# A change to a kernel

A Trainium2 kernel in raw Bass. Each change is traced through the code before it is run; then its result is given, and at the end why.

## The inputs

From the reference program:

~~~python
kernel_name = 'mk_xattn_ffn_d4_seqx_r8_f832e8'
~~~

The reference program's inputs, by name, type and shape:

~~~text
x: float32 [8, 256, 128]
ctx_768: float32 [8, 512, 96]
L0_xattn_Wq: float32 [128, 128]
L0_xattn_bq: float32 [128]
L0_xattn_Wk: float32 [96, 128]
L0_xattn_bk: float32 [128]
L0_xattn_Wv: float32 [96, 128]
L0_xattn_bv: float32 [128]
L0_xattn_Wo: float32 [128, 128]
L0_xattn_bo: float32 [128]
L0_xattn_ln_gamma: float32 [128]
L0_xattn_ln_beta: float32 [128]
L0_ffn_ln_g: float32 [128]
L0_ffn_ln_b: float32 [128]
L0_ffn_rW: float32 [128, 8]
L0_ffn_rb: float32 [8]
L0_ffn_W1: float32 [8, 128, 256]
L0_ffn_b1: float32 [8, 256]
L0_ffn_W2: float32 [8, 256, 128]
L0_ffn_b2: float32 [8, 128]
L1_xattn_W_d2v: float32 [128, 96]
L1_xattn_b_d2v: float32 [128]
L1_xattn_W_img: float32 [128, 128]
L1_xattn_b_img: float32 [128]
L1_xattn_W_txt: float32 [128, 128]
L1_xattn_b_txt: float32 [128]
L1_xattn_W_att0: float32 [64, 128]
L1_xattn_b_att0: float32 [64]
L1_xattn_W_att1: float32 [64, 128]
L1_xattn_b_att1: float32 [64]
L1_xattn_W_f1: float32 [512, 256]
L1_xattn_b_f1: float32 [512]
L1_xattn_W_f2: float32 [128, 512]
L1_xattn_b_f2: float32 [128]
L1_ffn_ln_g: float32 [128]
L1_ffn_ln_b: float32 [128]
L1_ffn_attn_w: float32 [128, 128]
L1_ffn_attn_b: float32 [128]
L1_ffn_gate_w: float32 [128, 8]
L1_ffn_w1: float32 [8, 128, 512]
L1_ffn_b1: float32 [8, 512]
L1_ffn_w2: float32 [8, 512, 128]
L1_ffn_b2: float32 [8, 128]
L1_ffn_next_w: float32 [128, 128]
L1_ffn_next_b: float32 [128]
L2_xattn_Wq: float32 [128, 512]
L2_xattn_Wk: float32 [96, 512]
L2_xattn_Wv: float32 [96, 512]
L2_xattn_Wo: float32 [512, 128]
L2_xattn_bo: float32 [128]
L2_ffn_W_Q: float32 [128, 128]
L2_ffn_W_K: float32 [128, 128]
L2_ffn_W_O: float32 [128, 128]
L2_ffn_W_inv: float32 [128, 128]
L2_ffn_V_fwd: float32 [8, 128, 64]
L2_ffn_W_fwd: float32 [8, 128, 64]
L2_ffn_U_fwd: float32 [8, 128, 64]
L2_ffn_b_fwd: float32 [8, 128]
L2_ffn_V_inv: float32 [8, 128, 64]
L2_ffn_W_inv_exp: float32 [8, 128, 64]
L2_ffn_U_inv: float32 [8, 128, 64]
L2_ffn_b_inv: float32 [8, 128]
L2_ffn_router_w1: float32 [128, 128]
L2_ffn_router_b1: float32 [128]
L2_ffn_router_w2: float32 [8, 128]
L2_ffn_router_b2: float32 [8]
L2_ffn_alpha_bi: float32 []
L2_ffn_expert_bias: float32 [8]
L3_xattn_Wq: float32 [128, 1024]
L3_xattn_Wk: float32 [96, 1024]
L3_xattn_Wv: float32 [96, 1024]
L3_xattn_Wo: float32 [1024, 128]
L3_xattn_bo: float32 [128]
L3_ffn_Wr: float32 [128, 8]
L3_ffn_br: float32 [8]
L3_ffn_W1: float32 [8, 128, 128]
L3_ffn_b1: float32 [8, 128]
L3_ffn_W2: float32 [8, 128, 128]
L3_ffn_b2: float32 [8, 128]
~~~

## The kernel

This version passes the check below. Parts that the changes do not touch are left out, as marked.

~~~python
from collections import namedtuple
from contextlib import ExitStack
import concourse.bass as bass
import numpy as np
from concourse import mybir
F32 = mybir.dt.float32
F32R = mybir.dt.float32r
BF16 = mybir.dt.bfloat16
I32 = mybir.dt.int32
ALU = mybir.AluOpType
ACT = mybir.ActivationFunctionType
AX = mybir.AxisListType
P = 128
B, T, D = 8, 256, 128
S, DC = 512, 96
N = B * T
TILES = N // P
TPB = T // P
KT = S // P
EPS = 1e-5
# ... lines 21 to 26 left out
C_SEL = C_INVN + TPB
# ... lines 28 to 42 left out
    def __init__(self, engine, sem, per_turn=0):
        self.engine, self.sem, self.per_turn = engine, sem, per_turn
# ... lines 45 to 67 left out
    def sems(self, names):
        return namedtuple("Semaphores", names)(*[self.sem(n) for n in names])
# ... lines 70 to 82 left out
    for first, end in runs:
        e.sem_clear(range(first, end))
def wait(e, sem, count):
    if not isinstance(count, int) or count > 0:
        e.wait_ge(sem, count)
def keep_busy(e, g, out, times):
    for _ in range(times):
        e.matmul(out[:, 0:P], g.ident, g.ident, start=True, stop=True)
# ... lines 91 to 100 left out
        self.g, self.tiles, self.twice = g, tiles, twice
# ... lines 102 to 104 left out
        self.stats = s.sb("ln_stats", [P, tiles, 6])
        self.mv = s.sb("ln_mean_var", [P, tiles, 2])
        self.held = s.sb("ln_held", [P, 1])
        self.var = s.sb("ln_var_eps", [P, tiles])
# ... lines 109 to 112 left out
        self.var_ready = s.sem("var_ready")
        self.rstd_ready = s.sem("rstd_ready")
# ... lines 115 to 137 left out
    def gpsimd(self, e, b):
        for n in range(self.norms):
            e.wait_ge(self.var_ready, self.norms * b + n + 1)
            e.tensor_tensor(self.rstd[:, :], self.var[:, :], self.g.neg_half[:, 0:self.tiles],
                            ALU.pow).then_inc(self.rstd_ready, 1)
    def tensor(self, e, b, out):
        e.wait_ge(self.z_ready, self.tiles * (b + 1))
        for i in range(self.tiles):
            last = e.transpose(out[:, i * P:(i + 1) * P], self.z[:, i, :], self.g.ident)
        last.then_inc(self.z_turned, 1)
class Ahead:
    def __init__(self, s, g, tiles, name="ahead", homes=None):
        self.g, self.tiles = g, tiles
        self.stats = s.sb(f"{name}_stats", [P, tiles, 6])
        self.mv = s.sb(f"{name}_mean_var", [P, tiles, 2])
        self.var = s.sb(f"{name}_var_eps", [P, tiles])
# ... lines 154 to 161 left out
        self.x_counted = s.sem(f"{name}_x_counted")
        self.neg_mean_ready = s.sem(f"{name}_neg_mean_ready")
        self.shift_ready = s.sem(f"{name}_shift_ready")
        self.var_ready = s.sem(f"{name}_var_ready")
        self.rstd_ready = s.sem(f"{name}_rstd_ready")
        self.z_ready = s.sem(f"{name}_z_ready")
        self.z_turned = s.sem(f"{name}_z_turned")
        self.z_kept = s.sem(f"{name}_z_kept")
        self.z_lo_ready = s.sem(f"{name}_z_lo_ready")
    def statistics(self, e, n, x, updated=None, count=0):
        if updated is not None:
            e.wait_ge(updated, count)
            e.memset(self.held[:, :], 0.0)
        for i in range(self.tiles):
            e.bn_stats(self.stats[:, i, :], x[i]).then_inc(self.x_counted, 1)
        e.wait_ge(self.x_counted, 2 * self.tiles * n + self.tiles)
        e.memset(self.held[:, :], 0.0)
        for i in range(self.tiles):
            e.bn_aggr(self.mv[:, i, :], self.stats[:, i, :]).then_inc(self.x_counted, 1)
        e.wait_ge(self.x_counted, 2 * self.tiles * n + 2 * self.tiles)
        e.tensor_scalar(self.var[:, :], self.mv[:, :, 1], EPS, None, ALU.add).then_inc(self.var_ready, 1)
    def gpsimd(self, e, n):
        e.wait_ge(self.var_ready, n + 1)
        e.tensor_tensor(self.rstd[:, :], self.var[:, :], self.g.neg_half[:, 0:self.tiles], ALU.pow).then_inc(self.rstd_ready, 1)
    def apply(self, e, n, x):
        e.wait_ge(self.rstd_ready, n + 1)
        for i in range(self.tiles):
            e.tensor_scalar(self.z[i], x[i], self.mv[:, i, 0:1], self.rstd[:, i:i + 1], ALU.subtract,
                            ALU.mult).then_inc(self.z_ready, 1)
    def negate_mean(self, e, n):
        e.tensor_scalar(self.neg_mean[:, :], self.mv[:, :, 0], -1.0, None, ALU.mult).then_inc(self.neg_mean_ready, 1)
    def shifts(self, e, n):
        e.wait_ge(self.neg_mean_ready, n + 1)
        e.wait_ge(self.rstd_ready, n + 1)
        e.tensor_tensor(self.shift[:, :], self.neg_mean[:, :], self.rstd[:, :], ALU.mult).then_inc(self.shift_ready, 1)
    def apply_scalar(self, e, n, x, tiles=None):
        e.wait_ge(self.shift_ready, n + 1)
        for i in tiles or range(self.tiles):
            e.activation(self.z[i], x[i], ACT.Identity, scale=self.rstd[:, i:i + 1],
                         bias=self.shift[:, i:i + 1]).then_inc(self.z_ready, 1)
    def tensor(self, e, n, out):
        e.wait_ge(self.z_ready, self.tiles * (n + 1))
        for i in range(self.tiles):
            last = e.transpose(out[:, i * P:(i + 1) * P], self.z[i], self.g.ident)
        last.then_inc(self.z_turned, 1)
# ... lines 207 to 237 left out
def l0_attention(nc, g, a):
    HEADS, HD = 16, 8
    GROUPS, GH = 4, 4
    STEPS = GROUPS * KT
    STACK = 4 * D
    with ExitStack() as ctx:
        s = Scope(nc, ctx, "l0a")
        front = Front(s, g)
        PARTS = 4
# ... lines 247 to 286 left out
        oT = s.sb("oT", [P, T])
        y, stats, mv, yvar, yrstd = g.l0_y.y, g.l0_y.stats, g.l0_y.mv, g.l0_y.var, g.l0_y.rstd
# ... lines 289 to 343 left out
        def _(e):
# ... lines 345 to 395 left out
            def update(b):
                per_batch = lambda ap: bcast(ap.unsqueeze(1), [P, TPB, D])
                xs = g.x[:, bass.ds(TPB * b, TPB), :]
                e.wait_ge(m.y_ready, TPB * b + TPB)
                e.tensor_tensor(y[:, :, :], y[:, :, :], per_batch(g.l0_gamma[:, :]), ALU.mult).then_inc(m.x_updated, 1)
                e.wait_ge(m.x_updated, 3 * b + 1)
                e.tensor_tensor(y[:, :, :], y[:, :, :], per_batch(g.l0_beta[:, :]), ALU.add).then_inc(m.x_updated, 1)
                e.wait_ge(m.x_updated, 3 * b + 2)
                e.tensor_tensor(xs, xs, y[:, :, :], ALU.add).then_inc(m.x_updated, 1)
# ... lines 405 to 419 left out
            def turn(b):
                before, after, after_that = parts(b)
# ... lines 422 to 468 left out
        def _(e):
            last_item = [None, None]
            def bank(n, kind, b, i=0):
                before = last_item[n % 2]
# ... lines 473 to 596 left out
            def between(b, n):
                before, after, after_that = parts(b)
# ... lines 599 to 622 left out
            def turn(b):
                before, after, _ = parts(b)
# ... lines 625 to 676 left out
        def _(e):
# ... lines 678 to 716 left out
            def turn(b):
                before, after, _ = parts(b)
# ... lines 719 to 746 left out
        def _(e):
# ... lines 748 to 886 left out
            def turn(b):
                before, after, after_that = parts(b)
# ... lines 889 to 978 left out
        self.stats = s.sb("y_stats", [P, TPB, 6])
        self.mv = s.sb("y_mean_var", [P, TPB, 2])
        self.var = s.sb("y_var", [P, TPB])
        self.rstd = s.sb("y_rstd", [P, TPB])
class FirstChunk:
    TILES = 4
    def __init__(self, s):
        CT = self.TILES
        self.w1_hi, self.w1_lo = s.sb("w1_hi", [P, E, 256], F32R), s.sb("w1_lo", [P, E, 256], F32R)
        self.stats = s.sb("stats", [P, CT, 6])
        self.mv = s.sb("mean_var", [P, CT, 2])
        self.var = s.sb("var_eps", [P, 2 * CT])
# ... lines 991 to 1013 left out
def l0_ffn(nc, g, a):
    HF = 256
    FT = HF // P
    CT = 4
# ... lines 1018 to 1033 left out
    with ExitStack() as ctx:
        s = Scope(nc, ctx, "l0f")
        first = g.l0_first
# ... lines 1037 to 1039 left out
        stats, mv, var, rstd, neg_mean = first.stats, first.mv, first.var, first.rstd, first.neg_mean
# ... lines 1041 to 1095 left out
        def _(e):
# ... lines 1097 to 1120 left out
            def end_attention():
                last = g.l0_y
                per_batch = lambda ap: bcast(ap.unsqueeze(1), [P, TPB, D])
                xs = g.x[:, TILES - TPB:TILES, :]
# ... lines 1125 to 1333 left out
        def _(e):
# ... lines 1335 to 1364 left out
            def base(c):
                wait(e, m.base_ready, 2 * c)
                wait(e, m.z_ready, CT * c)
                for t in range(CT):
                    xs = g.x[:, CT * c + t, :]
# ... lines 1370 to 1469 left out
        def _(e):
# ... lines 1471 to 1493 left out
            def statistics(c):
                if c == CHUNKS - 1:
                    e.wait_ge(m.last_updated, 3)
                for t in range(CT):
                    steps.add(e.bn_stats(stats[:, t, :], g.x[:, CT * c + t, :]))
                steps.settle()
                wait(e, m.z_ready, CT * (c - 1))
                for t in range(CT):
                    steps.add(e.bn_aggr(mv[:, t, :], stats[:, t, :]))
                steps.settle()
                wait(e, m.rstd_ready, c - 1)
                e.tensor_scalar(var[:, 0:CT], mv[:, :, 1], 1.0 + EPS, EPS * EPS, ALU.mult, ALU.add).then_inc(m.var_ready, 1)
                e.tensor_scalar(var[:, CT:2 * CT], mv[:, :, 1], EPS, None, ALU.add).then_inc(m.var_ready, 1)
                wait(e, m.base_ready, 2 * (c - 1))
                e.tensor_scalar(neg_mean[:, :], mv[:, :, 0], -1.0, None, ALU.mult).then_inc(m.neg_mean_ready, 1)
            def apply(c):
                e.wait_ge(m.rstd_ready, c)
                if c > 1:
                    e.wait_ge(m.aux_filled, aux_filled(c - 1, "z"))
                for t in range(CT):
                    e.tensor_scalar(z[:, t, :], g.x[:, CT * c + t, :], mv[:, t, 0:1], rstd[:, t:t + 1], ALU.subtract,
                                    ALU.mult).then_inc(m.z_ready, 1)
# ... lines 1516 to 1558 left out
            def finish(c):
                e.wait_ge(m.y_added, CT * E * (c + 1))
                e.wait_ge(m.x_based, CT * (c + 1))
                xs = g.x[:, CT * c:CT * (c + 1), :]
                e.tensor_tensor(xs, xs, acc[c % 2][:, :, :], ALU.add).then_inc(m.x_updated, 1)
            def add_last_to_x():
# ... lines 1565 to 1567 left out
                xs = g.x[:, CT * c:CT * (c + 1), :]
# ... lines 1569 to 1571 left out
                for t in range(CT):
                    xs = g.x[:, CT * c + t, :]
# ... lines 1574 to 1588 left out
            def scale_out(i, step, n):
                at = QW.index(n)
# ... lines 1591 to 1824 left out
class LastExperts:
    K = 2
    EARLY = B - 1
    def __init__(self, s, g, a):
        K = self.K
# ... lines 1830 to 1842 left out
    def w2(self, b, k):
        at = (b % 2 * self.K + k) * D
# ... lines 1845 to 1847 left out
    def load(self, sp, b):
        choice, at = (self.early, b) if b < self.EARLY else (self.final, 0)
        first, second = self.a["L3_ffn_W1"], self.a["L3_ffn_W2"]
        sp.wait_ge(choice.index_ready, 1)
        xs = [sp.value_load(choice.index_of(at, k), min_val=0, max_val=E - 1) for k in range(self.K)]
# ... lines 1853 to 1903 left out
    def gpsimd_bias(self, e, b):
        e.wait_ge(self.m.b2_kept, 1 if b < 4 else 2 if b < self.EARLY else 3)
        xs = self.x_of(b)
        e.tensor_tensor(xs, xs, bcast(self.b2[:, b, :].unsqueeze(1), [P, TPB, D]), ALU.add).then_inc(self.m.xe_biased, 1)
    def vector_update(self, e, b, src):
        e.wait_ge(self.m.xe_biased, b + 1)
        e.wait_ge(self.m.oe_ready, b + 1)
        xs = self.x_of(b)
        e.scalar_tensor_tensor(out=xs, in0=src[:, 0:T].rearrange("p (i d) -> p i d", d=D), scalar=1.0 / self.K, in1=xs,
                               op0=ALU.mult, op1=ALU.add).then_inc(self.m.xe_updated, 1)
def wide_attention(nc, g, name, HEADS, wq, wk, wv, wo, bo, last_tiles, last_tokens, a=None):
    HD = 64
    SCALE = HD ** -0.5
    C = HEADS // 2
    UNITS = 4
    AHEAD = 2
    (wq_hi, wq_lo), (wk_hi, wk_lo), (wv_hi, wv_lo) = wq, wk, wv
    z_hi, z_lo = g.z_hi, g.z_lo
    with ExitStack() as scope:
# ... lines 1923 to 1937 left out
        oT = g.arena[:, 2 * UNITS * S:2 * UNITS * S + C * T].rearrange("p (c t) -> p c t", t=T)
        ahead = Ahead(s, g, TPB)
# ... lines 1940 to 1965 left out
        def tiles_of(b):
            return [g.x[:, bass.ds(TPB * b + i, 1), :].squeeze(1) for i in range(TPB)]
# ... lines 1968 to 1986 left out
        def _(e):
# ... lines 1988 to 1997 left out
            def turn(b, side, more):
                xs = g.x[:, bass.ds(TPB * b, TPB), :]
# ... lines 2000 to 2035 left out
        def _(e):
            def project_q(b, c, side):
                n = C * b + c
                pair, tokens = slice(c * P, (c + 1) * P), bass.ds(b * T, T)
                wait(e, m.q_lo_ready, n)
                e.matmul(tps[0][:, 0:T], wq_hi[:, pair], z_hi[:, tokens], start=True, stop=False)
                e.matmul(tps[0][:, 0:T], wq_lo[:, pair], z_hi[:, tokens], start=False, stop=False)
                e.matmul(tps[0][:, 0:T], wq_hi[:, pair], z_lo[:, tokens], start=False, stop=True).then_inc(m.q_projected, 1)
            def project_k(b, c, side):
                n = C * b + c
                pair = slice(c * P, (c + 1) * P)
                wait(e, m.k_lo_ready, n)
                if c == 0:
                    e.wait_ge(m.c_lo_ready, b + 1)
                e.matmul(tps[1][:, :], wk_hi[:, pair], c_hi[side % SIDES][:, :], start=True, stop=False)
                e.matmul(tps[1][:, :], wk_lo[:, pair], c_hi[side % SIDES][:, :], start=False, stop=False)
                e.matmul(tps[1][:, :], wk_hi[:, pair], c_lo[side % SIDES][:, :], start=False, stop=True).then_inc(m.k_projected, 1)
            def project_v(b, c, side, out=None):
                out = work[1] if out is None else out
                half = slice(c // KT * 512, (c // KT + 1) * 512)
# ... lines 2056 to 2060 left out
                e.matmul(out[:, :], c_lo[side % SIDES][:, keys], wv_hi[:, half], start=False, stop=True).then_inc(m.v_projected, 1)
# ... lines 2062 to 2097 left out
            def weighted(b, c, side):
# ... lines 2099 to 2107 left out
                last.then_inc(m.o_ready, 1)
# ... lines 2109 to 2114 left out
            def join(b, i, out, pairs):
                e.wait_ge(m.o_kept, C * b + pairs.stop)
                for c in pairs:
                    last = e.matmul(out, oT[:, c, i * P:(i + 1) * P], wo[:, c, :], start=c == 0, stop=c == C - 1)
                return last
            def join_last(i, pairs):
                if i == 0 and pairs.start == 0:
                    e.wait_ge(m.q_lo_ready, C * B)
                    e.wait_ge(ahead.z_kept, B - 1)
# ... lines 2124 to 2129 left out
            def keep_warm(count):
                for i in range(count):
                    e.matmul(work[0][:, :], wq_hi[:, 0:P], z_hi[:, 0:512], start=True, stop=True)
            def turn(b, side, more):
                first = is_first(b)
                for c in range(C):
                    n = C * b + c
                    onward = c + AHEAD < C or more
                    on = (b, c + AHEAD, side) if c + AHEAD < C else (b + 1, c + AHEAD - C, 1 - side)
# ... lines 2139 to 2141 left out
                    if c == 0 and first:
                        scores(b, c)
                        project_q(0, 1, 0)
                        project_k(0, 1, 0)
# ... lines 2146 to 2148 left out
                    if c == 1 and first:
# ... lines 2150 to 2154 left out
                        project_q(0, 2, 0)
                        project_k(0, 2, 0)
                        for u in range(UNITS):
                            turned_in_cycle(b, c, turn_c, more, u)
                        project_q(0, 3, 0)
# ... lines 2160 to 2163 left out
                    if c == 2 and first:
                        e.wait_ge(m.v_kept, 4)
                        project_k(0, 3, 0)
                    if c == 2 and not first:
                        e.wait_ge(m.q_lo_ready, n + 2 if c + 1 < C or more else C * B)
                        for i in range(TPB):
                            last = join(b - 1, i, tps[0][:, i * P:(i + 1) * P], range(C))
                        last.then_inc(m.y_ready, 1)
                    weighted(*back)
                    if c == 3:
                        if onward:
                            turn_finished(b - 1, n - 1)
                        else:
                            e.wait_ge(m.q_lo_ready, C * B)
                            ahead.tensor(e, b - 1, tps[0])
                    if choosing and c == 4:
                        e.wait_ge(m.q_lo_ready, n + 2)
                        experts.early.tensor_scores(e, tps[0], g.zT[:, 0:(B - 1) * T:T])
                    if onward:
                        project_v(*on)
                        if choosing and c == 4:
# ... lines 2185 to 2195 stand in the diff
                    turned_in_cycle(b, c, turn_c, more, 0)
                    turned_in_cycle(b, c, turn_c, more, 1)
                    if choosing and c == 6:
                        e.wait_ge(m.k_lo_ready, C * B)
                        experts.early.tensor_turn(e, tps[1])
                    if closing and not experts:
                        join_last(0, range(0, C - 3))
                    if closing:
                        join_last(1, range(0, C - 3))
                    turned_in_cycle(b, c, turn_c, more, 2)
                    turned_in_cycle(b, c, turn_c, more, 3)
                    if c == 3 and first:
                        e.wait_ge(late.z_lo_ready, 1)
                        project_q(*on)
            project_q(0, 0, 0)
            keep_warm(2)
            project_k(0, 0, 0)
# ... lines 2213 to 2241 left out
            join_last(1, range(C - 1, C)).then_inc(m.y_ready, 1)
            if experts:
# ... lines 2244 to 2246 left out
                ahead.tensor(e, B - 1, bank(0))
                experts.tensor_hidden(e, 3, hidden_bank(3))
                e.wait_ge(ahead.z_kept, B)
# ... lines 2250 to 2265 left out
        def _(e):
            def keep_q(b, c):
# ... lines 2268 to 2270 left out
                e.activation(q_hi[c % 2][:, :], tps[0][:, 0:T], ACT.Copy, scale=SCALE).then_inc(m.q_hi_ready, 1)
            def keep_k(b, c):
# ... lines 2273 to 2275 left out
                e.activation(k_hi[c % 2][:, :], tps[1][:, :], ACT.Copy).then_inc(m.k_hi_ready, 1)
            def keep_v(b, c, side, src=work[1]):
                e.wait_ge(m.v_projected, C * b + c + 1)
                e.activation(values_of(side)[:, c % KT, c // KT * 512:(c // KT + 1) * 512], src[:, :], ACT.Copy).then_inc(m.v_kept, 1)
            def exps(b, c, u):
                n, at = C * b + c, slot(c, u)
# ... lines 2282 to 2284 left out
                e.activation(prob[at][:, :], scores_bank(b, c, u), ACT.Exp, bias=nmax[:, at:at + 1],
                             accum_out=rsum[:, at:at + 1]).then_inc(m.exp_ready, 1)
            def keep_turned(b, c, u, src):
                n = C * b + c
                e.wait_ge(m.turned, UNITS * n + u + 1)
                wait(e, m.o_ready, n - 1)
                e.activation(pT[c % 2][:, :, u % 2, u // 2 * P:u // 2 * P + P],
                             src[:, :].rearrange("p (t q) -> p t q", q=P), ACT.Copy).then_inc(m.pT_kept_act, 1)
            def keep_z(b, src):
                ahead.keep(e, b, g.zT[:, bass.ds(b * T, T)], src[:, 0:T])
            def turn(b, side, more):
                first = is_first(b)
                for c in range(C):
                    onward = c + AHEAD < C or more
                    on = (b, c + AHEAD, side) if c + AHEAD < C else (b + 1, c + AHEAD - C, 1 - side)
# ... lines 2300 to 2364 left out
        def _(e):
# ... lines 2366 to 2372 left out
            def maxima(b, c, i):
                at = slot(c, 2 * i)
# ... lines 2375 to 2378 left out
            def invert(b, c, i):
                at = slot(c, 2 * i)
# ... lines 2381 to 2391 left out
            def ahead_statistics(b):
                ahead.statistics(e, b, tiles_of(b), m.x_updated, TPB * (b + 1))
            def update(b, ys):
                e.wait_ge(m.x_biased, b + 1)
                e.wait_ge(m.y_ready, b + 1)
                for i in range(TPB):
                    xs = g.x[:, bass.ds(TPB * b + i, 1), :].squeeze(1)
                    e.tensor_tensor(xs, ys[i], xs, ALU.add).then_inc(m.x_updated, 1)
            def turn(b, side, more):
                first = is_first(b)
                for c in range(C):
                    onward = c + AHEAD < C or more
                    on = (b, c + AHEAD) if c + AHEAD < C else (b + 1, c + AHEAD - C)
# ... lines 2405 to 2500 left out
def l1_ffn(nc, g, a):
    FF = 512
    FT = FF // P
    MB = TILES // E
    PAIR = 2
    NT = PAIR * MB
    TURNS = E // PAIR
    W = MB * P
    HT = 4
    HID = 5
    HB = PAIR * FT // 2
# ... lines 2512 to 2514 left out
    with ExitStack() as ctx:
# ... lines 2516 to 2522 left out
        stats = s.sb("stats", [P, NT, 6])
        mv = s.sb("mean_var", [P, NT, 2])
        var = s.sb("var_eps", [P, 2 * NT])
# ... lines 2526 to 2537 left out
        ahead = Ahead(s, g, NT)
# ... lines 2539 to 2541 left out
        ops = s.ps("o")
# ... lines 2543 to 2692 left out
        def _(e):
# ... lines 2694 to 2705 left out
            def gelus(u, j):
                for f in range(FT):
                    n = j * FT + f
                    at = HB * u + n // 2
# ... lines 2710 to 2739 left out
        def _(e):
# ... lines 2741 to 2753 left out
            def statistics(u):
                e.wait_ge(m.x_fed, MB * (u + 1))
                for i, x in enumerate(expert_tiles(u)):
                    e.bn_stats(stats[:, i, :], x).then_inc(m.x_counted, 1)
                e.wait_ge(m.x_counted, 2 * NT * u + NT)
                for i in range(NT):
                    e.bn_aggr(mv[:, i, :], stats[:, i, :]).then_inc(m.x_counted, 1)
                e.wait_ge(m.x_counted, 2 * NT * (u + 1))
                wait(e, m.rstd_ready, 2 * u)
                e.tensor_scalar(var[:, NT:2 * NT], mv[:, :, 1], 1.0 + EPS, EPS * EPS, ALU.mult, ALU.add).then_inc(m.var_ready, 1)
                e.tensor_scalar(var[:, 0:NT], mv[:, :, 1], EPS, None, ALU.add).then_inc(m.var_ready, 1)
            def apply(u):
                x = expert_tiles(u)
                e.wait_ge(m.rstd_ready, 2 * u + 1)
                wait(e, m.z_turned, u - 1)
                for i in range(NT):
                    e.tensor_scalar(z[u % 2][:, i, :], x[i], mv[:, i, 0:1], rstd[:, NT + i:NT + i + 1], ALU.subtract,
                                    ALU.mult).then_inc(m.z_ready, 1)
                e.wait_ge(m.rstd_ready, 2 * u + 2)
                wait(e, m.xa_ready, u - 1)
                for i in range(NT):
                    e.tensor_scalar(inner[u % 2][:, i, :], x[i], mv[:, i, 0:1], rstd[:, i:i + 1], ALU.subtract,
                                    ALU.mult).then_inc(m.inner_ready, 1)
# ... lines 2777 to 2786 left out
            def update(u):
                e.wait_ge(m.og_ready, u + 1)
                for j in range(PAIR):
                    xs = x_e[:, PAIR * u + j, :, :]
                    e.tensor_tensor(xs, xs, og[:, j * MB:(j + 1) * MB, :], ALU.add).then_inc(m.x_updated, 1)
# ... lines 2792 to 2839 left out
def l2_ffn(nc, g, a):
    C = 4
    CT = 4
    W = CT * P
    TURNS = TILES // CT
    ROWS = 64
    with ExitStack() as outer:
# ... lines 2847 to 2849 left out
        wT = so.sb("wT", [P, N], F32R)
# ... lines 2851 to 2855 left out
        b_parts = so.sb("b_parts", [P, D], F32R)
        u_hi = g.split["2q"]
        u_lo = [g.z_lo[:, (2 + r) * W:(3 + r) * W] for r in range(2)]
        with ExitStack() as ctx:
# ... lines 2860 to 2864 left out
            PARTS = [(0, TILES - CT), (TILES - CT, TILES)]
# ... lines 2866 to 2929 left out
            def _(e):
# ... lines 2931 to 2942 left out
                def logits(c, r):
                    e.wait_ge(m.h_kept, 2 * c + r + 1)
                    part = c // (TURNS - 1)
                    for i in range(CT):
                        at = (r * TILES + CT * c + i) * E
# ... lines 2948 to 2950 left out
                for step in range(1, TURNS + 3):
# ... lines 2952 to 2961 left out
                    if 0 <= c < TURNS:
                        at = slice(c * W, (c + 1) * W)
# ... lines 2964 to 2974 left out
                e.wait_ge(late.z_kept, 1)
# ... lines 2976 to 2986 left out
            def _(e):
                for step in range(1, TURNS + 2):
# ... lines 2989 to 2991 left out
                    if 0 <= c < TURNS:
                        e.wait_ge(m.q_ready, c + 1)
                        e.activation(qT[0][:, c * W:(c + 1) * W], ring[place[c, "q"]][:, :], ACT.Copy).then_inc(m.q_kept, 1)
                    c = step - 2
                    if 0 <= c < TURNS:
                        e.wait_ge(m.iq_ready, c + 1)
                        e.activation(qT[1][:, c * W:(c + 1) * W], ring[place[c, "iq"]][:, :], ACT.Copy).then_inc(m.iq_kept, 1)
# ... lines 2999 to 3004 left out
                for n, (lo, hi) in enumerate(PARTS):
                    e.wait_ge(m.shifted_ready, n + 1)
                    e.activation(ex[:, :, lo:hi, :], shifted[:, :, lo:hi, :], ACT.Exp).then_inc(m.ex_ready, 1)
# ... lines 3008 to 3011 left out
            def _(e):
# ... lines 3013 to 3025 left out
                for step in range(1, TURNS + 2):
                    c = step - 1
                    if 0 <= c < TURNS:
                        e.wait_ge(m.k_ready, c + 1)
                        for n in range(CT // TPB):
                            e.tensor_tensor_scan(cum[0][:, c * W + n * T:c * W + (n + 1) * T], ones[:, :],
# ... lines 3032 to 3034 left out
                    if 0 <= c < TURNS:
                        e.wait_ge(m.ic_ready, c + 1)
                        e.tensor_copy(cum[1][:, c * W:(c + 1) * W], ring[place[c, "ic"]][:, :]).then_inc(m.ic_kept, 1)
                e.tensor_copy(sel[:, :], g.const[:, C_SEL:C_SEL + 2 * C * P]).then_inc(m.b_ready, 1)
                e.tensor_copy(b_parts[0:ROWS, :], g.l2_b[:, :]).then_inc(m.b_ready, 1)
                e.tensor_copy(b_parts[ROWS:P, :], zero[ROWS:P, :]).then_inc(m.b_ready, 1)
                e.wait_ge(m.b_ready, 3)
                low = slice(ROWS // 2, ROWS)
                e.tensor_tensor(b_parts[low, :], g.l2_b[low, :], b_parts[low, :], ALU.subtract).then_inc(m.b_ready, 1)
# ... lines 3044 to 3046 left out
                def shift(n):
                    lo, hi = PARTS[n]
                    e.wait_ge(m.logits_ready, 2 * (hi // CT))
                    then(e.tensor_tensor(biased[:, :, lo:hi, :],
                                         lps[n][:, 0:2 * TILES * E].rearrange("p (r i e) -> p r i e", r=2, e=E)[:, :, lo:hi, :],
                                         bcast(bias[:, :].unsqueeze(1).unsqueeze(1), shape(n)), ALU.add))
                    then(e.tensor_reduce(red[0][:, :, lo:hi], biased[:, :, lo:hi, :], AX.X, ALU.max))
                    e.tensor_tensor(shifted[:, :, lo:hi, :], biased[:, :, lo:hi, :],
                                    bcast(red[0][:, :, lo:hi].unsqueeze(3), shape(n)), ALU.subtract).then_inc(m.shifted_ready, 1)
                def total(n):
                    lo, hi = PARTS[n]
                    e.wait_ge(m.ex_ready, n + 1)
                    then(e.tensor_reduce(red[1][:, :, lo:hi], ex[:, :, lo:hi, :], AX.X, ALU.add))
                    then(e.reciprocal(red[2][:, :, lo:hi], red[1][:, :, lo:hi]))
                def place_weights(n):
                    lo, hi = PARTS[n]
                    then(e.tensor_tensor(red[3][:, :, lo:hi], red[2][:, :, lo:hi], scale[:, :, lo:hi], ALU.mult))
                    then(e.tensor_tensor(w[:, :, lo:hi, :], ex[:, :, lo:hi, :], bcast(red[3][:, :, lo:hi].unsqueeze(3), shape(n)), ALU.mult))
                    twice = [bcast(w[:, r, lo:hi, :].unsqueeze(2), [P, hi - lo, 2, E]) for r in range(2)]
                    for r in range(2):
                        e.tensor_copy(places_of[:, lo:hi, :, r, 0, :], twice[r]).then_inc(m.w_st_ready, 1)
                    for r in range(2):
                        e.wait_ge(m.w_st_ready, 4 * n + r + 1)
                        e.tensor_tensor(places_of[:, lo:hi, :, r, 1, :], twice[r], places_of[:, lo:hi, :, r, 0, :],
                                        ALU.subtract).then_inc(m.w_st_ready, 1)
# ... lines 3072 to 3081 left out
                e.wait_ge(m.b_ready, 4)
        with ExitStack() as ctx:
            s = Scope(nc, ctx, "l2f_experts")
            q_hi = [s.sb(f"q_hi{r}", [P, W], F32R) for r in range(2)]
            q_lo = [s.sb(f"q_lo{r}", [P, W], F32R) for r in range(2)]
            c_hi = [s.sb(f"c_hi{r}", [P, W], F32R) for r in range(2)]
            c_lo = [s.sb(f"c_lo{r}", [P, W], F32R) for r in range(2)]
            xv = [g.zT[:, i * W:(i + 1) * W] for i in range(2)]
            xy = [g.zT[:, (2 + i) * W:(3 + i) * W] for i in range(2)]
            prod = [s.sb(f"prod{i}", [P, W]) for i in range(2)]
            prod_hi = [s.sb("prod_hi", [P, W], F32R)[:, :], g.z_hi[:, 3 * W:4 * W]]
            prod_lo = [s.sb(f"prod_lo{i}", [P, W], F32R) for i in range(2)]
            oT = s.sb("oT", [P, W])
            xps = [s.ps(f"xv{i}") for i in range(2)]
            yps = [s.ps(f"yw{i}") for i in range(2)]
# ... lines 3097 to 3104 stand in the diff
            def tiles_of(u):
# ... lines 3106 to 3111 stand in the diff
                    e.wait_ge(m.hi_ready, 4 * u + 2 * r + 2)
                    e.tensor_tensor(low[r][:, :], full[r][:, u * W:(u + 1) * W], high[r][:, :], ALU.subtract).then_inc(m.lo_ready, 1)
                def product_low(k):
# ... lines 3115 to 3120 stand in the diff
                            low_part(u, 1, q_lo, qT, q_hi)
                        if n == 2:
# ... lines 3123 to 3134 stand in the diff
            @block.tensor
            def _(e):
                def products(u, n):
                    r, c = divmod(n, C)
                    if u == 0 and n == 0:
                        e.wait_ge(m.hi_ready, 1)
                    elif c == 0:
                        e.wait_ge(m.lo_ready, 4 * u + 2 * r - 1)
                    pair = slice(c * P, (c + 1) * P)
                    wait(e, m.xv_kept, STEPS * u + n - 1)
                    for k, (x, y) in enumerate(((v_hi, q_hi), (v_lo, q_hi), (v_hi, q_lo))):
                        if u == 0 and n == 0 and k == 2:
                            e.wait_ge(m.first_lo_ready, 1)
                        last = e.matmul(xps[n % 2][:, :], x[r][:, pair], y[r][:, :], start=k == 0, stop=k == 2)
                    last.then_inc(m.xv_ready, 1)
                    wait(e, m.xy_kept, STEPS * u + n - 1)
                    if u == 0 and n == 0:
                        e.wait_ge(m.first_lo_ready, 2)
                    elif c == 0:
                        e.wait_ge(m.lo_ready, 4 * u + 2 * r)
                    for k, (x, y) in enumerate(((w_hi, c_hi), (w_lo, c_hi), (w_hi, c_lo))):
                        last = e.matmul(yps[n % 2][:, :], x[r][:, pair], y[r][:, :], start=k == 0, stop=k == 2)
                    last.then_inc(m.yw_ready, 1)
                    wait(e, m.prod_ready, STEPS * u + n - 1)
                    e.matmul(wps[n % 2][:, :], sel[:, r * C * P + c * P:r * C * P + (c + 1) * P], wT[:, u * W:(u + 1) * W],
                             start=True, stop=True).then_inc(m.wb_ready, 1)
                def out(u, n):
# ... lines 3162 to 3194 stand in the diff
                    wait(e, m.yw_ready, STEPS * (u - 1) + 4 * r + 4)
                    e.activation(q_hi[r][:, :], qT[r][:, bass.ds(u * W, W)], ACT.Copy).then_inc(m.hi_ready, 1)
                    e.activation(c_hi[r][:, :], cum[r][:, bass.ds(u * W, W)], ACT.Copy).then_inc(m.hi_ready, 1)
                def keep_xv(u, n):
                    e.wait_ge(m.xv_ready, STEPS * u + n + 1)
# ... lines 3200 to 3207 stand in the diff
                        keep_xv(u, n)
                        if k:
                            product_high(k - 1)
                        if n == 0:
# ... lines 3212 to 3223 stand in the diff
                    e.wait_ge(m.prod_ready, k + 1)
                    wait(e, m.prod_used, k - 1)
                    e.activation(prod_hi[k % 2], prod[k % 2][:, :], ACT.Copy).then_inc(m.prod_hi_ready, 1)
# ... lines 3227 to 3232 stand in the diff
            def _(e):
                def multiply(u, n):
                    e.wait_ge(m.xv_kept, STEPS * u + n + 1)
                    e.wait_ge(m.yw_ready, STEPS * u + n + 1)
                    e.tensor_tensor(xy[n % 2][:, :], xv[n % 2][:, :], yps[n % 2][:, :], ALU.mult).then_inc(m.xy_kept, 1)
                    e.wait_ge(m.wb_ready, STEPS * u + n + 1)
# ... lines 3239 to 3269 stand in the diff
    INV_SQRT = 1.0 / np.sqrt(D)
    with ExitStack() as outer:
        so = Scope(nc, outer, "l1a")
        l1 = g.l1
        q, wscale, step, inverse, top = l1.q, l1.wscale, l1.step, l1.inverse, l1.top
        CTX, VIS, IMG, Z, FUSED, HID = range(6)
        img, avg, zT = l1.img, l1.avg, l1.zT
        hid = l1.big[:, :].rearrange("p (f n) -> p f n", f=FT)
        def w(n):
            return wscale[:, QW.index(n):QW.index(n) + 1]
        with ExitStack() as ctx:
            s = Scope(nc, ctx, "l1a_att")
            R = 2
            STEPS = R * B
            ORDER = [(0, 0), (1, 0), (2, 0), (0, 1)]
# ... lines 3285 to 3287 left out
            AT = {which: n for n, which in enumerate(ORDER)}
# ... lines 3289 to 3305 left out
            kT_ps, kr_ps, f_ps, ops = s.ps("kT"), s.ps("k_rows"), s.ps("f"), s.ps("o")
            sps = [s.ps(f"scores{i}") for i in range(TPB)]
            tps = [s.ps(f"turned{i}") for i in range(TPB)]
            m = s.sems(["scales_ready", "first_shifted", "first_shifted_z", "i_shifted", "z_shifted", "quantised_i", "quantised_z", "kT_projected",
                        "kT_kept", "kr_projected", "kr_kept", "f_projected", "f0_ready", "scores_ready", "max_ready",
                        "exp_ready", "rinv_ready", "prob_ready", "turned", "pT_kept", "o_ready", "f_updated", "top_ready",
                        "avg_scaled", "end_divided", "table_loaded"])
            block = s.block()
            def column(n, k):
                c = TPB * (n % 4) + k
                return slice(c, c + 1)
            @block.vector
            def _(e):
                def quantise_i(b):
# ... lines 3320 to 3323 left out
                    e.tensor_scalar(qi[:, b * S:(b + 1) * S], shift_i[b % 2][:, :], MAGIC, None, ALU.subtract
                                    ).then_inc(m.quantised_i, 1)
                def quantise_z(u):
# ... lines 3327 to 3330 left out
                    e.tensor_scalar(qz[:, u * 2 * T:(u + 1) * 2 * T], shift_z[:, :], MAGIC, None, ALU.subtract
# ... lines 3332 to 3335 left out
                def keep_rows(n):
                    r = ORDER[n][1]
                    e.wait_ge(m.kr_projected, n + 1)
                    wait(e, m.o_ready, n - KEPT_ROWS + 1)
# ... lines 3340 to 3352 left out
                def update(n):
                    b, r = ORDER[n]
                    z = zT[:, b * T:(b + 1) * T]
                    e.wait_ge(m.o_ready, n + 1)
                    e.scalar_tensor_tensor(out=z, in0=ops[:, 0:T], scalar=0.1, in1=z, op0=ALU.mult, op1=ALU.add
                                           ).then_inc(m.f_updated, 1)
# ... lines 3359 to 3558 left out
        with ExitStack() as ctx:
# ... lines 3560 to 3577 left out
            def _(e):
                for u in range(TILES // 4):
                    e.wait_ge(m.quantised, CHUNKS)
                    xs = g.x[:, 4 * u:4 * u + 4, :]
# ... lines 3582 to 3673 left out
def build(nc, a, stages=None):
    with ExitStack() as ctx, ExitStack() as for_l3, ExitStack() as for_l2, ExitStack() as for_arena, ExitStack() as for_l0, ExitStack() as for_turning, ExitStack() as for_l1, ExitStack() as for_wide, ExitStack() as for_zT:
# ... lines 3676 to 3758 left out
        g.l2_woT = transposed("l2_woT", "L2_ffn_W_O")
# ... lines 3760 to 3778 left out
        for i, w in enumerate(("L2_ffn_b_fwd", "L2_ffn_b_inv")):
            for part in range(4):
                at = 32 * (part // 2) + 16 * i + 8 * (part % 2)
# ... lines 3782 to 3852 left out
~~~

## The check

Each version is built for the chip and then run in the instruction-level simulator with its race detector on. The run must end, and the outputs must be finite and agree with the reference within bounds. A version can fail by a data race, a semaphore race, a deadlock, NaN or inf, wrong values, a read of memory that it has not written, or a refusal by the build. The simulator fills memory that was never written with NaN and refuses most reads of bytes that still belong to an earlier tile.

## Change 1, to the kernel above

~~~diff
--- before.py
+++ after.py
@@ -2185,11 +2185,14 @@
                             e.wait_ge(experts.early.scores_taken, 1)
                         if c == 2 and not first:
                             e.wait_ge(m.x_updated, TPB * b)
-                        if c == 3 and not first:
-                            e.wait_ge(ahead.z_kept, b)
-                        if not (c == 3 and first):
+                        if c == 3:
+                            project_k(*on)
+                            if not first:
+                                e.wait_ge(ahead.z_kept, b)
+                                project_q(*on)
+                        else:
                             project_q(*on)
-                        project_k(*on)
+                            project_k(*on)
                     closing = c == C - 1 and not more
                     if closing and experts:
                         join_last(0, range(0, C - 3))
@@ -3097,8 +3100,8 @@
             wps = [s.ps(f"weights{i}") for i in range(2)]
             ops = s.ps("out")
             ups = s.ps("update")
-            m = s.sems(["hi_ready", "lo_ready", "xv_ready", "xv_kept", "yw_ready", "xy_kept", "wb_ready", "prod_ready",
-                        "prod_hi_ready", "prod_lo_ready", "first_lo_ready", "prod_used", "o_ready", "oT_kept", "y_ready", "x_updated"])
+            m = s.sems(["last_lo_ready", "hi_ready", "lo_ready", "xv_ready", "xv_kept", "yw_ready", "xy_kept", "wb_ready", "prod_ready",
+                        "prod_hi_ready", "prod_lo_ready", "first_lo_ready", "prod_used", "oT_kept", "y_ready", "x_updated"])
             STEPS = 2 * C
             ahead = Ahead(s, g, CT, homes=[w[:, :] for w in (g.l1_attn_w, g.l1_next_w, g.l1_next_b, g.l1_bf2)])
             block = s.block()
@@ -3106,6 +3109,8 @@
                 return [g.x[:, bass.ds(CT * u + i, 1), :].squeeze(1) for i in range(CT)]
             def tokens_of(z, u):
                 return z[:, bass.ds(u * W, W)]
+            def out_ps(u, i):
+                return xps[1] if u == TURNS - 1 and i >= CT // 2 else ups
             @block.gpsimd
             def _(e):
                 def low_part(u, r, low, full, high):
@@ -3115,6 +3120,12 @@
                     e.wait_ge(m.prod_hi_ready, k + 1)
                     wait(e, m.prod_used, k - 1)
                     e.tensor_tensor(prod_lo[k % 2][:, :], prod[k % 2][:, :], prod_hi[k % 2], ALU.subtract).then_inc(m.prod_lo_ready, 1)
+                def norm_scales(u):
+                    e.wait_ge(ahead.x_counted, 2 * CT * (u + 1))
+                    e.tensor_scalar(ahead.var[:, :], ahead.mv[:, :, 1], EPS, None, ALU.add).then_inc(ahead.var_ready, 1)
+                    ahead.negate_mean(e, u)
+                    ahead.gpsimd(e, u)
+                    ahead.shifts(e, u)
                 for u in range(TURNS):
                     for n in range(STEPS):
                         if n == 0:
@@ -3123,12 +3134,12 @@
                             low_part(u, 1, c_lo, cum, c_hi)
                         if n == 4 and u + 1 < TURNS:
                             low_part(u + 1, 0, q_lo, qT, q_hi)
-                        if n == 5 and u > 0:
-                            ahead.gpsimd(e, u - 1)
-                            ahead.shifts(e, u - 1)
-                        if n == 7 and u + 1 < TURNS:
+                        if n == 5 and u + 1 < TURNS:
                             low_part(u + 1, 0, c_lo, cum, c_hi)
-                        product_low(STEPS * u + n)
+                        if n == 6 and u > 0:
+                            norm_scales(u - 1)
+                        if STEPS * u + n < STEPS * TURNS - 1:
+                            product_low(STEPS * u + n)
             def turns(e, turn):
                 for u in range(TURNS):
                     turn(u, u > 0, u + 1 < TURNS)
@@ -3162,33 +3173,55 @@
                     r, c = divmod(n, C)
                     if n == 0:
                         wait(e, m.oT_kept, u)
-                    e.wait_ge(m.prod_lo_ready, STEPS * u + n + 1)
                     at = slice(c * P, (c + 1) * P)
-                    e.matmul(ops[:, :], u_hi[r][:, at], prod_hi[n % 2], start=n == 0, stop=False)
+                    if n == 0:
+                        e.matmul(ops[:, :], b_parts[:, :], wT[:, u * W:(u + 1) * W], start=True, stop=False)
+                    e.wait_ge(m.prod_hi_ready, STEPS * u + n + 1)
+                    e.matmul(ops[:, :], u_hi[r][:, at], prod_hi[n % 2], start=False, stop=False)
                     e.matmul(ops[:, :], u_lo[r][:, at], prod_hi[n % 2], start=False, stop=False)
-                    e.matmul(ops[:, :], u_hi[r][:, at], prod_lo[n % 2][:, :], start=False, stop=False).then_inc(m.prod_used, 1)
-                    if n == STEPS - 1:
-                        e.matmul(ops[:, :], b_parts[:, :], wT[:, u * W:(u + 1) * W], start=False, stop=True).then_inc(m.o_ready, 1)
+                    if u == TURNS - 1 and n == STEPS - 1:
+                        ahead.tensor(e, TURNS - 2, ups)
+                        keep_busy(e, g, xps[0], 2)
+                    if u == TURNS - 1 and n == STEPS - 1:
+                        e.wait_ge(m.last_lo_ready, 1)
+                    else:
+                        e.wait_ge(m.prod_lo_ready, STEPS * u + n + 1)
+                    last = e.matmul(ops[:, :], u_hi[r][:, at], prod_lo[n % 2][:, :], start=False, stop=n == STEPS - 1)
+                    last.then_inc(m.prod_used, 1)
                 def output(u):
-                    e.wait_ge(m.oT_kept, u + 1)
-                    wait(e, ahead.z_lo_ready, u)
+                    if u == TURNS - 1:
+                        e.wait_ge(ahead.z_lo_ready, u)
+                        e.wait_ge(m.xv_kept, STEPS * TURNS)
+                    elif u > 1:
+                        e.wait_ge(ahead.z_lo_ready, u - 1)
+                    elif u:
+                        e.wait_ge(m.x_updated, u)
                     for i in range(CT):
-                        last = e.matmul(ups[:, i * P:(i + 1) * P], oT[:, i * P:(i + 1) * P], g.l2_woT[:, :], start=True, stop=True)
+                        if u < TURNS - 1 and i == 0:
+                            e.wait_ge(m.oT_kept, u + 1)
+                        if u == TURNS - 1 and i % 2 == 0:
+                            e.wait_ge(m.oT_kept, u + 1 + i // 2)
+                        last = e.matmul(out_ps(u, i)[:, i * P:(i + 1) * P], oT[:, i * P:(i + 1) * P], g.l2_woT[:, :], start=True, stop=True)
+                        if u == TURNS - 1 and i == 1:
+                            last.then_inc(m.y_ready, 1)
                     last.then_inc(m.y_ready, 1)
                 def turn(u, before, after):
                     for n in range(STEPS):
                         products(u, n)
                         if n >= 2 or before:
                             out(u + (n - 2) // STEPS, (n - 2) % STEPS)
-                        if n == 3 and before:
+                        if n == 2 and before:
                             output(u - 1)
-                        if n == 1 and u > 1:
+                        if n == 5 and u > 1:
+                            e.wait_ge(m.x_updated, u)
                             ahead.tensor(e, u - 2, ups)
                 turns(e, turn)
-                ahead.tensor(e, TURNS - 2, ups)
                 out(TURNS - 1, STEPS - 2)
+                e.wait_ge(m.xv_kept, STEPS * TURNS - 1)
                 out(TURNS - 1, STEPS - 1)
+                keep_busy(e, g, xps[0], 3)
                 output(TURNS - 1)
+                keep_busy(e, g, xps[0], 4)
             @block.scalar
             def _(e):
                 def split(u, r):
@@ -3200,8 +3233,15 @@
                     wait(e, m.xy_kept, STEPS * u + n - 1)
                     e.activation(xv[n % 2][:, :], xps[n % 2][:, :], ACT.Copy).then_inc(m.xv_kept, 1)
                 def keep_o(u):
-                    e.wait_ge(m.o_ready, u + 1)
-                    e.activation(oT[:, :], ops[:, :], ACT.Copy).then_inc(m.oT_kept, 1)
+                    e.wait_ge(m.prod_used, STEPS * (u + 1))
+                    if u < TURNS - 1:
+                        e.activation(oT[:, :], ops[:, :], ACT.Copy).then_inc(m.oT_kept, 1)
+                    else:
+                        for half in (slice(0, W // 2), slice(W // 2, W)):
+                            e.activation(oT[:, half], ops[:, half], ACT.Copy).then_inc(m.oT_kept, 1)
+                def apply(u, tiles):
+                    e.wait_ge(ahead.rstd_ready, u + 1)
+                    ahead.apply_scalar(e, u, tiles_of(u), tiles)
                 def turn(u, before, after):
                     for n in range(STEPS):
                         k = STEPS * u + n
@@ -3212,12 +3252,14 @@
                             split(u, 1)
                         if n == 1 and before:
                             keep_o(u - 1)
+                        if n == 2 and u > 1:
+                            apply(u - 2, range(0, CT))
                         if n == 4 and after:
                             split(u + 1, 0)
-                        if n in (6, 7) and before:
-                            ahead.apply_scalar(e, u - 1, tiles_of(u - 1), range(2 * (n - 6), 2 * (n - 6) + 2))
-                        if n == 2 and u > 1:
+                        if n == 5 and u > 1:
                             keep_z(u - 2)
+                        if n == 7 and not after:
+                            apply(u - 1, range(0, 2))
                 def keep_z(u):
                     ahead.keep(e, u, tokens_of(g.z_hi, u), ups[:, :])
                 def product_high(k):
@@ -3227,6 +3269,7 @@
                 split(0, 0)
                 turns(e, turn)
                 product_high(STEPS * TURNS - 1)
+                apply(TURNS - 2, range(2, CT))
                 keep_z(TURNS - 2)
                 keep_o(TURNS - 1)
             @block.vector
@@ -3239,31 +3282,45 @@
                     e.wait_ge(m.xy_kept, STEPS * u + n + 1)
                     wait(e, m.prod_lo_ready, STEPS * u + n - 1)
                     e.tensor_tensor(prod[n % 2][:, :], xy[n % 2][:, :], wps[n % 2][:, :], ALU.mult).then_inc(m.prod_ready, 1)
-                def update(u):
-                    e.wait_ge(m.y_ready, u + 1)
-                    xs = g.x[:, bass.ds(CT * u, CT), :]
-                    e.tensor_tensor(xs, ups[:, :].rearrange("p (i d) -> p i d", d=D), xs, ALU.add).then_inc(m.x_updated, 1)
-                def ahead_statistics(u):
-                    ahead.statistics(e, u, tiles_of(u), m.x_updated, u + 1)
-                    ahead.negate_mean(e, u)
+                def update(u, lo=0, hi=CT, ys=0):
+                    e.wait_ge(m.y_ready, u + 1 + ys)
+                    xs = g.x[:, bass.ds(CT * u + lo, hi - lo), :]
+                    y = out_ps(u, lo)[:, lo * P:hi * P].rearrange("p (i d) -> p i d", d=D)
+                    e.tensor_tensor(xs, y, xs, ALU.add).then_inc(m.x_updated, 1)
+                def count(u):
+                    e.wait_ge(m.x_updated, u + 1)
+                    for i, x in enumerate(tiles_of(u)):
+                        e.bn_stats(ahead.stats[:, i, :], x).then_inc(ahead.x_counted, 1)
+                def aggregate(u):
+                    e.wait_ge(ahead.x_counted, 2 * CT * u + CT)
+                    for i in range(CT):
+                        e.bn_aggr(ahead.mv[:, i, :], ahead.stats[:, i, :]).then_inc(ahead.x_counted, 1)
+                def last_product_low(k):
+                    e.wait_ge(m.prod_hi_ready, k + 1)
+                    e.wait_ge(m.prod_used, k - 1)
+                    e.tensor_tensor(prod_lo[k % 2][:, :], prod[k % 2][:, :], prod_hi[k % 2], ALU.subtract).then_inc(m.last_lo_ready, 1)
                 def keep_z_low(u):
                     ahead.low(e, u, tokens_of(g.z_lo, u), ups[:, :], tokens_of(g.z_hi, u))
                 def turn(u, before, after):
                     for n in range(STEPS):
                         multiply(u, n)
+                        if n == 3 and before:
+                            update(u - 1)
                         if n == 4 and before:
-                            update(u - 1)
-                            ahead_statistics(u - 1)
-                        if n == 2 and u > 1:
+                            count(u - 1)
+                        if n == 5 and before:
+                            aggregate(u - 1)
+                        if n == 6 and u > 1:
                             keep_z_low(u - 2)
                 e.wait_ge(m.hi_ready, 1)
                 e.tensor_tensor(q_lo[0][:, :], qT[0][:, 0:W], q_hi[0][:, :], ALU.subtract).then_inc(m.first_lo_ready, 1)
                 e.wait_ge(m.hi_ready, 2)
                 e.tensor_tensor(c_lo[0][:, :], cum[0][:, 0:W], c_hi[0][:, :], ALU.subtract).then_inc(m.first_lo_ready, 1)
                 turns(e, turn)
-                e.wait_ge(m.prod_used, STEPS * (TURNS - 1) + C)
+                last_product_low(STEPS * TURNS - 1)
                 keep_z_low(TURNS - 2)
-                update(TURNS - 1)
+                update(TURNS - 1, 0, CT // 2)
+                update(TURNS - 1, CT // 2, CT, 1)
 QW = ["d2v", "img", "txt", "att0", "att1", "f1", "f2"]
 def l1_attention(nc, g, a):
     FT = 4
~~~

### Trace

1. The hunks, in order.
- `wide_attention` tensor turn: at c == 3 `project_k` (bank `tps[1]`) now precedes the `ahead.z_kept` wait and `project_q` (`tps[0]`).
- `l2_ffn` semaphores: `last_lo_ready` added, `o_ready` removed.
- `out_ps(u, i)`: `xps[1]` for u = 3, i ≥ 2, else `ups`.
- GpSimd: new `norm_scales` (reads `ahead.mv`, writes `var`, `neg_mean`, `rstd`, `shift`) at n == 6; `c_lo` part moved to n == 5; `product_low(31)` dropped.
- Tensor: bias matmul first in `ops`; waits split; `output` at n == 2; `ahead.tensor` at n == 5; `keep_busy` into `xps[0]`.
- Scalar: `keep_o` waits on `prod_used`, halves for u = 3; `apply` and `keep_z` moved.
- Vector: `update`, `count`, `aggregate` at n = 3, 4, 5; `keep_z_low` at n = 6; `last_product_low`; wait on `prod_used` 28 removed.
Constants: TURNS = 4, CT = 4, C = 4, STEPS = 8, W = 512, k = 8u + n.

2. First hunk. `project_k` waits `k_lo_ready >= n` itself and writes only `tps[1]`; `project_q` still follows `z_kept >= b`. For the first batch `project_k` ran there before as well. Its own wait covers the bank.

3. Semaphore counts. `prod_used` rises once per `out`, 32 in all; `keep_o(u)` waits 8(u+1), set by the `stop` matmul, and the Trainium skill, "TensorE: Matmul & The Clock Gate", states that matmuls end in program order. `oT_kept`: 1, 2, 3, then 4 and 5; `output(3)` waits 4 at i = 0 and 5 at i = 2. `y_ready`: 1 to 3, then 4 and 5; the last updates wait 4 and 5. `prod_lo_ready` reaches 31; the largest wait is `out(3,6)`, 31. `x_counted` gains 8 per u, as in `statistics`. All waits are reachable.

4. Group in `ops`. `start=True` sits on the bias matmul over the whole bank, after `oT_kept >= u`; `stop` on n = 7. `b_parts` and `wT` are written in the earlier block, now only read earlier within this one. One group, same sum.

5. `prod_lo`, `prod_hi`, `prod`. `last_product_low(31)` writes `prod_lo[1]` after `prod_used >= 30`, which is `out` k = 29, the last reader; that `out` waited `prod_lo_ready >= 30`, covering the GpSimd write too. A PE wait on `prod_hi_ready >= k+1` guards the two high matmuls. Does `keep_o(u-1)` at scalar n = 1 block? It needs `out(u-1,7)`, issued at tensor n = 1, needing `product_high` of k = 8u−1, done at scalar n = 0, and `product_low` of the same k, which GpSimd does after it. No cycle.

6. Bank `ups`, turn u. Tensor n = 2: `output(u-1)` writes. For argument 1 it waits `x_updated >= 1`; for 2 it waits `z_lo_ready >= 1`, the `keep_z_low(0)` of vector turn 2, n = 6, which follows `ahead.tensor(0)` at turn 2, n = 5. `ahead.tensor(u-2)` waits `x_updated >= u`, set by `update(u-1)`, the reader of that output. `output(2)` at turn 3, n = 2 writes, `update(2)` gives 3, `ahead.tensor(1)` waits 3. The bodies of `ahead.keep` and `ahead.low` are left out; `low` takes `z_hi` as an input. In the tail `ahead.tensor(2, ups)` inside `out(3,7)` overwrites what `keep_z_low(1)` read at vector (3,6). It follows `prod_hi_ready >= 32`, hence `prod_ready >= 32` from `multiply(3,7)`, issued after `keep_z_low(1)`. The increment is a later vector instruction's, and the Trainium skill, "VectorE: DVE Perf Modes", says the next op does not start until the pipe empties, but also that a next op that is not held starts earlier. The old code leaned on a like chain; this read-then-write is the weakest edge so far.

7. `xps` banks in the tail. `keep_busy(xps[0])` follows `xv_kept >= 31`, the copy of k = 30, last reader of `xps[0]`. `output(3)` writes `xps[1]` after `xv_kept >= 32` and `ups` after `z_lo_ready >= 3`. `update(3,0,2)` reads `ups` while i = 2, 3 write `xps[1]`: different banks. The two `keep_o` halves read `ops` with no writer left. Closed by those waits.

8. `oT` rewritten by `keep_o(u)`: `output(u-1)` precedes, in PE order, the matmul giving `prod_used` 8(u+1). Ordered.

9. `stats` and `mv`. `count(u)` waits `x_updated >= u+1`; `aggregate` waits 8u+4; `norm_scales` waits 8u+8. `aggregate(1)` at vector (2,5) overwrites `mv` read by `norm_scales(0)` at GpSimd (1,6). `multiply(2,5)` waits `prod_lo_ready >= 20`, a GpSimd instruction after `shifts(0)`, whose inputs waited `neg_mean_ready` and, through `rstd_ready`, `var_ready`. Also `apply(0)` waited `shift_ready >= 1` on scalar before `keep_xv(2,3)`, which vector waits on. Chain complete. Operands are SBUF only, so GpSimd's lack of PSUM access does not matter here. `var` goes to `ALU.pow` behind `var_ready`; `shifts` waits both of its inputs.

10. `rstd` and `shift`, single buffers. `apply(0)` at scalar (2,2) reads them; `norm_scales(1)` at GpSimd (2,6) overwrites after `x_counted >= 16`, from `aggregate(1)` after `multiply(2,5)`, which waits `xv_kept >= 22`, a scalar increment after `apply(0)`. More directly, `multiply(2,5)` waits `yw_ready >= 22`, which precedes `ahead.tensor(0)`, so that route gives nothing; the order rests on later scalar instructions. `product_low(21)` precedes `norm_scales(1)` and waits `prod_hi_ready >= 22`, also a later scalar increment. The Trainium skill, "PSUM — Partial Sum Buffer", calls the scalar queue strict FIFO but does not say completion order for it. Four steps of chained scalar instructions with their own waits lie between. Same for `apply(1)` at (3,2) against `norm_scales(2)` at (3,6).

11. `z` tiles. `apply(1)` at scalar (3,2) overwrites `z`, read by `ahead.tensor(0)` at tensor (2,5); `keep_xv(3,2)` waits `xv_ready >= 27`, a later matmul. `apply(2, range(0,2))` at scalar (3,7) against `ahead.tensor(1)` at tensor (3,5): `keep_xv(3,7)` waits `xv_ready >= 32`, later again. `z_ready` reaches 12 after `apply(2, 2..3)`, which follows `product_high(31)`; the tail transpose waits 12. No cycle: `keep_o(3)` waits 32 after `keep_z(2)`, and `last_lo_ready` needs only `prod_hi_ready` 32 and `prod_used` 30.

12. The removed wait and `z_lo`. `u_lo` is `g.z_lo` columns 2W:3W (r = 0) and 3W:4W (r = 1). `keep_z_low(2)` writes 2W:3W, last read by `out(3,3)`. It now follows `last_product_low`'s `prod_used >= 30`, above the old 28. `keep_z_low(1)` writes W:2W, free. `prod_hi[1]` is `z_hi` 3W:4W; `keep_z(2)` writes 2W:3W. No overlap.

13. `x`. `apply(u)` reads tiles of u after `update(u)` through the `x_counted` chain; the last updates touch tiles 12 to 15 only.

14. Weighing. No certain fault appears: counts are reachable, every bank has its wait. The riskiest new accesses are the tail `ahead.tensor(e, TURNS - 2, ups)` after `keep_z_low(1)`, closed by `e.wait_ge(m.prod_hi_ready, STEPS * u + n + 1)` through `multiply(3,7)`, and the `rstd` overwrite of step 10. Both rest on a later instruction of the reading engine. The version should pass; a data race is the next likeliest result.

Verdict before the run: it passes the check (chance of passing: 66 in 100).

### Result

The version passed the check.

## Why change 1 passed

A near version failed with a data race:

~~~text
PsumBankConflict: PSUM bank conflict (core 0): DVE READ(l2f_experts_update_ps) and the earlier PE WRITE(l2f_experts_update_ps) both use PSUM bank 7, partitions 0-31, and nothing orders them: the earlier instruction is PE instruction #4395 and engine DVE is only synchronized with PE instructions through #4393.
Prior Instruction I-10186 :  PE Matmult out=[dt.float32@l2f_experts_update_ps_set+384:[[512, 128], [1, 128]]] in=[dt.float32@w_l2_woT_set:[[128, 128], [1, 128]], dt.float32@l2f_experts_oT_set+384:[[512, 128], [1, 128]]] start_tensor_calc=True stop_tensor_calc=True tile_size=(128, 128) tile_position=(0, 0)  update:S[l2f_experts_y_ready]++1
[cut]
~~~

From that version to this one:

~~~diff
--- before.py
+++ after.py
@@ -3110,4 +3110,6 @@
             def tokens_of(z, u):
                 return z[:, bass.ds(u * W, W)]
+            def out_ps(u, i):
+                return xps[1] if u == TURNS - 1 and i >= CT // 2 else ups
             @block.gpsimd
             def _(e):
@@ -3190,4 +3192,5 @@
                     if u == TURNS - 1:
                         e.wait_ge(ahead.z_lo_ready, u)
+                        e.wait_ge(m.xv_kept, STEPS * TURNS)
                     elif u > 1:
                         e.wait_ge(ahead.z_lo_ready, u - 1)
@@ -3199,5 +3202,5 @@
                         if u == TURNS - 1 and i % 2 == 0:
                             e.wait_ge(m.oT_kept, u + 1 + i // 2)
-                        last = e.matmul(ups[:, i * P:(i + 1) * P], oT[:, i * P:(i + 1) * P], g.l2_woT[:, :], start=True, stop=True)
+                        last = e.matmul(out_ps(u, i)[:, i * P:(i + 1) * P], oT[:, i * P:(i + 1) * P], g.l2_woT[:, :], start=True, stop=True)
                         if u == TURNS - 1 and i == 1:
                             last.then_inc(m.y_ready, 1)
@@ -3283,5 +3286,5 @@
                     e.wait_ge(m.y_ready, u + 1 + ys)
                     xs = g.x[:, bass.ds(CT * u + lo, hi - lo), :]
-                    y = ups[:, lo * P:hi * P].rearrange("p (i d) -> p i d", d=D)
+                    y = out_ps(u, lo)[:, lo * P:hi * P].rearrange("p (i d) -> p i d", d=D)
                     e.tensor_tensor(xs, y, xs, ALU.add).then_inc(m.x_updated, 1)
                 def count(u):
~~~

The tightest place is the split final update. `output(3)` raises `y_ready` to 4 after the matmul of i = 1 and to 5 after i = 3. `update(TURNS - 1, 0, CT // 2)` waits only for 4, so the Vector engine reads `ups` columns 0:256 while TensorE may still issue i = 2 and 3.

In the near version those two matmuls also wrote `ups`. The message names that pair: a DVE read of `l2f_experts_update_ps` against the PE write at offset 384 (i = 3, #4395), with DVE synchronized only through #4393 (i = 1), both in bank 7.

The message counts the conflict by bank and partitions, not by columns: two engines on one bank × quadrant collide even on disjoint columns, with an error status and wrong reads. The old code read `ups` once, after the last matmul's `y_ready`.

Here `out_ps` returns `xps[1]` for `u == TURNS - 1 and i >= CT // 2`, so the early read and the late writes use different banks, and the second update reads `xps[1]` after `y_ready >= 5`. `e.wait_ge(m.xv_kept, STEPS * TURNS)` (32) orders the write after `keep_xv(3, 7)`, the last earlier reader of `xps[1]`. The chip is not run.

The trace in hindsight. Step 7 decided it: `ups` is read while i = 2, 3 write `xps[1]`, after `xv_kept >= 32`. Steps 10 and 14 were wrong that the `rstd` and `shift` overwrite rests only on a later scalar instruction: `ahead.tensor(0)` waits `z_ready >= 4`, raised by `apply(0)` itself; `products(2, 6)` then gives `xv_ready` 23, `keep_xv(2, 6)` waits for it before `product_high(21)` gives `prod_hi_ready` 22, and `product_low(21)` waits for that before `norm_scales(1)`. Step 6 was wrong, as far as `ups` goes, that the old code leaned on a like chain: there `output` waited on `z_lo_ready`, and `ahead.tensor` followed `x_updated` through `z_ready`, both raised by the readers themselves. Step 14 ranked other accesses as riskiest and left out this bank split, the one the near version broke. Step 6 rested on the left-out bodies of `ahead.keep` and `ahead.low`; step 4 on the left-out writer of `wT` and the block boundary. The pass shows that the race detector accepts the tail edge of step 6, where a later instruction of the reading engine carries the increment; it settles nothing about the chip.

To carry over. When a change lets a reader start on part of a PSUM tile through an early semaphore increment, check that the matmuls still to come write another bank, not just other columns, and that the borrowed bank's last reader is waited for.
